# A change to a kernel

A Trainium2 kernel in Tile. Each change is traced through the code before it is run; then its result is given, and at the end why.

## The inputs

From the reference program:

~~~python
kernel_name = 'mk_gnn_ffn_d2_gnn_r16_4c6610'
~~~

The reference program's inputs, by name, type and shape:

~~~text
x: float32 [3125, 256]
src: int32 [103125]
dst: int32 [103125]
L0_gnn_W1: float32 [256, 256]
L0_gnn_al1: float32 [256]
L0_gnn_ar1: float32 [256]
L0_gnn_b1: float32 [256]
L0_gnn_W2: float32 [256, 256]
L0_gnn_al2: float32 [256]
L0_gnn_ar2: float32 [256]
L0_gnn_b2: float32 [256]
L0_gnn_W3: float32 [256, 256]
L0_gnn_al3: float32 [256]
L0_gnn_ar3: float32 [256]
L0_gnn_b3: float32 [256]
L0_ffn_gate_w: float32 [256, 16]
L0_ffn_gate_b: float32 [16]
L0_ffn_w1: float32 [16, 256, 512]
L0_ffn_w2: float32 [16, 256, 512]
L0_ffn_w3: float32 [16, 512, 256]
L1_gnn_W: float32 [256, 256]
L1_gnn_M: float32 [256, 256]
L1_ffn_W1: float32 [256, 1024]
L1_ffn_b1: float32 [1024]
L1_ffn_Wg: float32 [1024, 8]
L1_ffn_bg: float32 [8]
L1_ffn_Wd: float32 [8, 1024, 256]
L1_ffn_bd: float32 [8, 256]
~~~

## The kernel

This version passes the check below. Parts that the changes do not touch are left out, as marked.

~~~python
from contextlib import ExitStack
import math
import concourse.bass as bass
import concourse.tile as tile
from concourse import mybir
from concourse.bass import ds
from concourse.masks import make_identity
from concourse._compat import with_exitstack
F32 = mybir.dt.float32
F16 = mybir.dt.float16
BF16 = mybir.dt.bfloat16
I32 = mybir.dt.int32
# ... lines 13 to 15 left out
OP = mybir.AluOpType
AX = mybir.AxisListType
PSUM = bass.MemoryType.PSUM
DRAM = bass.MemoryType.DRAM
P = 128
N = 3125
NT = 25
LAST = N - (NT - 1) * P
NP = NT * P
D = 256
# ... lines 26 to 44 left out
    with tc.tile_pool(name="edges", bufs=1) as ep, \
# ... lines 46 to 50 left out
        key = ep.tile([EP, ET], F32, name="key")
# ... lines 52 to 60 left out
        with tc.tile_pool(name="eps", bufs=2, space=PSUM) as pp:
# ... lines 62 to 117 left out
        with tc.tile_pool(name="oh", bufs=2) as op_, \
             tc.tile_pool(name="ctb", bufs=2) as cp, \
             tc.tile_pool(name="acc", bufs=1, space=PSUM) as ap_, \
# ... lines 121 to 129 left out
                    acc = ap_.tile([P, 4, 512], F32, name="acc")
# ... lines 131 to 176 left out
    with tc.tile_pool(name="ln", bufs=1) as one, tc.tile_pool(name="lnw", bufs=3) as wp, \
# ... lines 178 to 194 left out
    ps = pp.tile([P, D], F32, name="ps_m")
# ... lines 196 to 199 left out
    for j, to in enumerate((el, er)):
# ... lines 201 to 206 left out
    at = wp.tile([P, n, e], F32, name="fm_at")
    nc.vector.tensor_tensor(at, p, m[:, :, None].to_broadcast([P, n, e]), op=OP.is_equal)
    places = iota[:, None, :].to_broadcast([P, n, e])
    nc.vector.tensor_tensor(at, at, places, op=OP.mult)
    i = wp.tile([P, n], F32, name="fm_i")
    nc.vector.tensor_reduce(i, at, AX.X, OP.min)
    hot = wp.tile([P, n, e], F32, name="fm_hot")
# ... lines 214 to 226 left out
    with tc.tile_pool(name="gw", bufs=1) as cp, tc.tile_pool(name="gh", bufs=2) as hp:
# ... lines 228 to 242 left out
        with tc.tile_pool(name="g0", bufs=1) as p0, tc.tile_pool(name="g0w", bufs=2) as wp, \
# ... lines 244 to 250 left out
        with tc.tile_pool(name="gr", bufs=1) as rp, tc.tile_pool(name="gb", bufs=2) as bp, \
# ... lines 252 to 280 left out
                    acc = op_.tile([P, D + 1], F32, name="acc")
# ... lines 282 to 312 left out
    with tc.tile_pool(name="e1", bufs=1) as cp, tc.tile_pool(name="ew", bufs=2) as ep, \
# ... lines 314 to 319 left out
        with tc.tile_pool(name="egw", bufs=2) as wp, tc.tile_pool(name="egp", bufs=1, space=PSUM) as pp:
# ... lines 321 to 338 left out
        with tc.tile_pool(name="ep1", bufs=3, space=PSUM) as pp, \
# ... lines 340 to 368 left out
def sum_layer(tc, x, xnT, ct, w, m):
    nc = tc.nc
    with tc.tile_pool(name="s1", bufs=1) as cp, tc.tile_pool(name="sb", bufs=3) as bp, \
# ... lines 372 to 404 left out
    row = cp.tile([nh, P], F32, name="t_b1r")
    nc.scalar.dma_start(row, b1.rearrange("(k p) -> k p", p=P))
    col = cp.tile([P, nh], F32, name="t_b1")
    with tc.tile_pool(name="tp0", bufs=1, space=PSUM) as pp:
        ps = pp.tile([P, nh], F32, name="ps_b1")
# ... lines 410 to 412 left out
def top1_layer(tc, x, xnT, iota, weights, out):
# ... lines 414 to 416 left out
    with tc.tile_pool(name="th", bufs=2) as hp, tc.tile_pool(name="ts", bufs=2) as wp, \
         tc.tile_pool(name="tph", bufs=2, space=PSUM) as pp, \
         tc.tile_pool(name="tpg", bufs=2, space=PSUM) as pg, \
# ... lines 420 to 455 left out
SUBS = NX0 * (CAP0 - EACH * P) // SHARE
BETWEEN = 5
CAP1 = 1024
SLOTS = (N + NX1 * (P - 1)) // P
# ... lines 460 to 464 left out
def counters(tc, cp):
    nc = tc.nc
    before = cp.tile([P, P], BF16, name="before")
    nc.gpsimd.memset(before, 1.0)
    nc.gpsimd.affine_select(before, before, pattern=[[1, P]], compare_op=OP.is_gt, fill=0.0, base=0,
                            channel_multiplier=-1)
    every = cp.tile([P, P], BF16, name="every")
    nc.gpsimd.memset(every, 1.0)
    return before, every
def table(nc, pool, behind, func):
    one = pool.tile([P, 1], F32, name="table")
    nc.scalar.activation(one, behind[:, 0:1], func, scale=0.0, bias=1.0)
def keep_warm(nc, ps, held, rows, times):
    for _ in range(times):
        nc.tensor.matmul(ps, held, rows, start=True, stop=True)
def independent(tc, group, made):
    tc.declare_no_dep(made.ins, group=group, reason="rows of different tokens")
    tc.add_to_no_dep_group(group, made.ins)
class Router:
    def __init__(self, tc, cp, ident, eps, iota, count, rows, sums, gate_w, gate_b, table):
        nc = self.nc = tc.nc
        self.table = table
        self.tc, self.ident, self.eps, self.iota, self.rows, self.sums = tc, ident, eps, iota, rows, sums
        self.before, self.every = count
        self.gw = cp.tile([P, KD, NX0], F32, name="gate_w")
        nc.sync.dma_start(self.gw, gate_w.rearrange("(k p) e -> p k e", p=P))
        self.gb = cp.tile([P, NX0], F32, name="gate_b")
        nc.sync.dma_start(self.gb, spread(gate_b, NX0))
        spare = cp.tile([P, D], F32, name="spare")
        nc.gpsimd.memset(spare, 0.0)
        for q in range(0, CAP0, P):
            nc.sync.dma_start(sums[NP + q:NP + q + P], spare)
        self.real = cp.tile([P, NT], F32, name="real")
        nc.gpsimd.memset(self.real, 1.0)
        nc.gpsimd.affine_select(self.real, self.real, pattern=[[-P, NT]], compare_op=OP.is_gt, fill=0.0, base=N,
# ... lines 500 to 502 left out
        self.pre = cp.tile([P, NT + 1, NX0], BF16, name="pre0")
# ... lines 504 to 510 left out
    def group(self, wp, rp, pp, x, t0, n):
        tc, nc = self.tc, self.nc
        tiles = range(t0, t0 + n)
        mv = wp.tile([P, n, 2], F32, name="g_mv")
        rstd = wp.tile([P, 2, n], F32, name="g_rstd")
        own = []
# ... lines 517 to 526 left out
        def gate():
            pz = pp.tile([P, n, NX0], F32, name="ps_z")
            for i, t in enumerate(tiles):
                row = rp.tile([P, ROW0], F32, name="row")
# ... lines 531 to 541 left out
        def send():
# ... lines 543 to 548 left out
            if t0 + n == NT - 1:
                table(nc, wp, m2, AF.Sqrt)
            nc.vector.tensor_scalar(wt[:, 0], m2, 1.0, None, op0=OP.add)
            nc.vector.reciprocal(wt[:, 0], wt[:, 0])
            nc.vector.tensor_tensor(wt[:, 1], m2, wt[:, 0], op=OP.mult)
            sel = wp.tile([P, n, NX0], BF16, name="g_sel")
            both = wp.tile([P, n, NX0], F32, name="g_both")
            nc.vector.tensor_tensor(both, hot1, hot2, op=OP.add)
            nc.vector.tensor_tensor(sel, both, self.real[:, t0:t0 + n, None].to_broadcast([P, n, NX0]), op=OP.mult)
            for i, t in enumerate(tiles):
                nc.vector.tensor_tensor(self.pre[:, t + 1], self.pre[:, t], sel[:, i], op=OP.add)
            rank = pp.tile([P, n, NX0], F32, name="ps_z")
            nc.tensor.matmul(rank, self.before, sel, start=True, stop=False)
            nc.tensor.matmul(rank, self.every, self.pre[:, t0:t0 + n], start=False, stop=True)
            place = wp.tile([P, n, NX0], F32, name="g_place")
            nc.vector.tensor_tensor(place, rank, self.first[:, None, :].to_broadcast([P, n, NX0]), op=OP.add)
            to = wp.tile([P, 2, n], I32, name="g_to")
            for j, hot in enumerate((hot1, hot2)):
                nc.vector.tensor_tensor(hot, hot, place, op=OP.mult)
                tf = wp.tile([P, n], F32, name="g_tf")
                nc.vector.tensor_reduce(tf, hot, AX.X, OP.add)
                nc.vector.tensor_tensor(to[:, j], tf, self.off[:, t0:t0 + n], op=OP.add)
            for i, t in enumerate(tiles):
                other = rp.tile([P, ROW0], F32, name="row2")
# ... lines 573 to 580 left out
    def finish(self, cp, pp, over):
# ... lines 582 to 589 left out
        own = cp.tile([1, NX0], F32, name="more_own")
# ... lines 591 to 595 left out
        table = self.table
# ... lines 597 to 599 left out
        last = cp.tile([1, SUBS], F32, name="more_last")
        nc.gpsimd.iota(last, pattern=[[0, SUBS // 2], [SHARE, 2]], base=NX0 * NP, channel_multiplier=0,
                       allow_small_or_imprecise_dtypes=True)
# ... lines 603 to 615 left out
def routed_experts(tc, x, room, ident, rows, sums, places, w1, w2, w3, load):
# ... lines 617 to 619 left out
    with tc.tile_pool(name="rw", bufs=3) as ep, tc.tile_pool(name="rx", bufs=2) as xp, \
         tc.tile_pool(name="rs", bufs=2) as sp, tc.tile_pool(name="ry", bufs=3) as yp, \
# ... lines 622 to 637 left out
        def fetch(e, behind):
            a = ep.tile([P, KD, HID0], F32, name="w1")
            b = ep.tile([P, KD, HID0], F32, name="w2")
            o = op_.tile([P, nh, D], F32, name="w3")
            if 0 < e < 3:
                for to in (a, b, o):
                    nc.gpsimd.tensor_copy(to[:, 0, 0:1], behind)
            dma = (nc.sync if 0 < e < 3 else nc.scalar).dma_start
            dma(a, w1[e].rearrange("(k p) h -> p k h", p=P))
            dma(b, w2[e].rearrange("(k p) h -> p k h", p=P))
            dma(o, w3[e].rearrange("(k p) f -> p k f", p=P))
            return a, b, o
# ... lines 650 to 757 left out
def routed_top1(tc, x, xnT, ident, iota, count, weights, rows, out, over):
    nc = tc.nc
    before, every = count
    (a, b1, (g, fold), gb), (d, bd) = weights
    nh = HID1 // P
    with tc.tile_pool(name="u1", bufs=1) as cp:
# ... lines 764 to 769 left out
        real = cp.tile([P, NT], F32, name="real")
        nc.gpsimd.memset(real, 1.0)
        nc.gpsimd.affine_select(real, real, pattern=[[-P, NT]], compare_op=OP.is_gt, fill=0.0, base=N,
                                channel_multiplier=-1)
        off = cp.tile([P, NT], F32, name="off")
        nc.vector.tensor_scalar(off, real, -float(NX1 * NP), float(NX1 * NP), op0=OP.mult, op1=OP.add)
        pre = cp.tile([P, NT + 1, NX1], BF16, name="pre")
        nc.vector.memset(pre[:, 0], 0.0)
        table = cp.tile([1, 2, SLOTS], I32, name="table")
        warm = cp.tile([P, P], F32, name="warm")
        nc.gpsimd.memset(warm, 0.0)
        rest = cp.tile([1, 1], I32, name="rest")
        end = cp.tile([1, 4, 2 * NX1], F32, name="end")
        nc.vector.memset(end, 0.0)
        with tc.tile_pool(name="uh", bufs=2) as hp, tc.tile_pool(name="uw", bufs=2) as wp, \
# ... lines 785 to 813 left out
                sel = wp.tile([P, nt, NX1], BF16, name="sel")
# ... lines 815 to 825 left out
                to = wp.tile([P, nt], I32, name="to")
# ... lines 827 to 833 left out
                    row = rp.tile([P, ROW1], F32, name="row")
# ... lines 835 to 912 left out
        def pools(stack, bufs):
            return [stack.enter_context(tc.tile_pool(name=name, bufs=b, **kw)) for name, b, kw in (
# ... lines 915 to 921 left out
PAIR = 2 * P
GROUPS = [(c, min(PAIR, N - c)) for c in range(0, N, PAIR)]
# ... lines 924 to 926 left out
FINISH = [(0, 20), (2, 16), (4, 4), (5, 16)]
TERMS = 18
EARLIER = 16
# ... lines 930 to 949 stand in the diff
    w, al, ar, b = layers[i]
    we = cp.tile([P, KD, D + 2], F32, name="we")
    at = cp.tile([P, 2, D], F32, name="wa")
    bt = cp.tile([P, D], F32, name="wb")
    if behind is not None:
        for to in (we[:, 0], at[:, 0], at[:, 1], bt):
            nc.gpsimd.tensor_copy(to[:, 0:1], behind)
    nc.sync.dma_start(at[:, 0], spread(al, D))
    nc.sync.dma_start(at[:, 1], spread(ar, D))
    nc.sync.dma_start(we[:, :, :D], w.rearrange("(k p) f -> p k f", p=P))
    def products(behind=None):
        nc.sync.dma_start(bt, spread(b, D))
        junk = one.tile([P, D], F32, name="wjunk")
        if behind is not None:
            nc.vector.tensor_copy(junk[:, 0:1], behind)
        for k in range(KD):
            for j in range(2):
                nc.vector.scalar_tensor_tensor(junk, we[:, k, :D], 1.0, at[:, j], op0=OP.mult, op1=OP.mult,
                                               accum_out=we[:, k, D + j:D + j + 1])
    return we, bt, products
# ... lines 970 to 972 left out
def block(big, d=D):
    return big.tile([P, NT * ROW], F32, name="big")[:, :NT * d].rearrange("p (t d) -> p t d", d=d)
class Sources:
    def __init__(self, tc, big, small):
        self.nc = tc.nc
        self.h = block(big, ROW)
        self.rho = self.h[:, :, D + 1]
        self.lr = small.tile([P, 2, NT], F32, name="lr")
        for to in (self.h[:, NT - 1], self.lr[:, :, NT - 1]):
            self.nc.gpsimd.memset(to, 0.0)
    def put(self, pp, t, r, xTs, w, at=()):
        self.keep(t, r, self.multiply(pp, r, xTs, w, at))
    def multiply(self, pp, r, xTs, w, at=()):
        nc, pss = self.nc, []
        for i, xT in enumerate(xTs):
            ps = at[i] if i < len(at) else pp.tile([P, D + 2], F32, name="ps_m")
            for k in range(KD):
                nc.tensor.matmul(ps[:r], xT[:, k], w[:, k], start=(k == 0), stop=(k == KD - 1))
            pss.append(ps)
        return pss
    def keep(self, t, r, pss):
        nc, n = self.nc, len(pss)
        for i, ps in enumerate(pss):
            nc.vector.tensor_scalar(self.lr[:r, :, t + i], ps[:r, D:], -HELD, HELD, op0=OP.max, op1=OP.min)
        nc.scalar.activation(self.h[:r, t:t + n, D], self.lr[:r, 0, t:t + n], AF.Exp, scale=0.2)
        nc.scalar.activation(self.rho[:r, t:t + n], self.lr[:r, 0, t:t + n], AF.Exp, scale=0.8)
        for i, ps in enumerate(pss):
            nc.scalar.activation(self.h[:r, t + i, :D], ps[:r, :D], AF.Copy, scale=self.h[:r, t + i, D:D + 1])
def dense_attention(tc, dram, counts, x_in, big, ident, eps, layers, src, dst, rows, high, make_router, over, count):
    nc = tc.nc
    with tc.tile_pool(name="dw", bufs=1) as cp, tc.tile_pool(name="dwl", bufs=2) as wl, \
# ... lines 1004 to 1006 left out
        with tc.tile_pool(name="dp", bufs=6) as pmp, tc.tile_pool(name="ds", bufs=2) as sp, \
             tc.tile_pool(name="dpa", bufs=2, space=PSUM) as ap_, \
# ... lines 1009 to 1038 left out
            turned = ap_.tile([P, 2, CHUNK], F32, name="acc")
            made = ap_.tile([P, 2, CHUNK], F32, name="acc")
# ... lines 1041 to 1064 left out
            for a, (c, n) in enumerate(GROUPS):
# ... lines 1066 to 1073 left out
                later = turn(a + 1) if a + 1 < len(GROUPS) else None
# ... lines 1075 to 1078 left out
            def terms(now, a):
                c, n = GROUPS[a]
                ps = pp.tile([P, PAIR], F32, name="ps_m")
                for q in range(0, n, P):
                    nc.tensor.transpose(ps[:, q:q + P], now.lr[:, 1, (c + q) // P:(c + q) // P + 1].to_broadcast([P, P]),
                                        ident)
                tau = sp.tile([P, PAIR], F32, name="tau")
                nc.scalar.activation(tau[:, :n], ps[:, :n], AF.Exp, scale=-0.8)
                return tau
            def onward_steps(at, y, t, r, name, nxt, w, save):
                held = {}
                def turn():
                    ps = pp.tile([P, KD, P], F32, name="ps_m")
                    for k in range(KD):
                        nc.tensor.transpose(ps[:, k, :r], y()[:r, k * P:(k + 1) * P], ident[:r, :r])
                    yT = held["yT"] = sp.tile([P, KD, P], F32, name=name)
                    nc.scalar.activation(yT[:, :, :r], ps[:, :, :r], AF.Relu)
                def multiply():
                    ps, = nxt.multiply(pp, r, [held["yT"][:, :, :r]], w)
                    raw = raws[0].tile([P, D + 2], F32, name="raw", bufs=2)
                    nc.scalar.copy(raw[:r], ps[:r])
                    held["ps"] = [raw]
# ... lines 1101 to 1117 stand in the diff
                    zp = third.enter_context(tc.tile_pool(name="rop", bufs=1, space=PSUM))
# ... lines 1119 to 1147 stand in the diff
                    ahead = list(pairs[a + 1]) if i == 0 and a + 1 < len(GROUPS) else []
                    ready = []
                    tau = tau_next or terms(now, a)
                    acc = ap_.tile([P, 2, CHUNK], F32, name="acc")
                    rest = []
                    if last:
                        for q, t, r in tiles:
                            xi = sp.tile([P, D], F32, name=f"y{q // P}")
                            nc.sync.dma_start(xi[:r], x_in[t * P:t * P + r])
# ... lines 1157 to 1168 stand in the diff
                            locator.find(FIND.index((a, s)) + 1, kp, tau[:, 0:1])
                        later.sort(key=lambda e: e[0])
                        while later and later[0][0] <= s:
                            later.pop(0)[1]()
                        if n <= P // 2:
                            if s % SOME == 0:
                                m = min(SOME, NT - s)
                                few = sp.tile([P, SOME, n], F32, name="few")
                                nc.vector.tensor_tensor(few[:, :m], tau[:, None, :n].to_broadcast([P, m, n]),
                                                        now.rho[:, s:s + m, None].to_broadcast([P, m, n]), op=OP.max)
                                nc.vector.tensor_tensor(few[:, :m], few[:, :m], edges[:, s:s + m, :n], op=OP.mult)
                            at = s % 2 * (P // 2)
# ... lines 1181 to 1190 stand in the diff
                        while ready and ready[0][0] <= s:
# ... lines 1192 to 1202 stand in the diff
                            now_apart.pop(0)[1]()
# ... lines 1204 to 1210 stand in the diff
                            ready.append((s + 2, ahead.pop(0)))
                    def divide(tiles=tiles, acc=acc, rest=rest, b=bt_i, last=last):
                        col = sp.tile([P, 2], F32, name="col")
                        nt, r0 = len(tiles), tiles[0][2]
# ... lines 1215 to 1224 left out
                        for j, (q, t, r) in enumerate(tiles):
                            if last:
                                to, add = y_out[:r, t], rest[j][:r]
                            else:
                                y = sp.tile([P, D], F32, name=f"y{j}")
                                rest.append(y)
                                to, add = y[:r], b[:r]
# ... lines 1232 to 1268 stand in the diff
                what()
            router.finish(wp, zp, over)
            ps = pp.tile([4, P], F32, name="ps_m")
# ... lines 1272 to 1274 left out
            ps = pp.tile([1, 4], F32, name="ps_m")
# ... lines 1276 to 1291 left out
        ps = pp.tile([P, KD, P], F32, name="ps_n")
# ... lines 1293 to 1295 left out
def dense_sum(tc, x, xnT, counts, ws, wm, ident, eps, total):
    nc = tc.nc
    with tc.tile_pool(name="s1", bufs=1) as cp, tc.tile_pool(name="sb", bufs=4) as bp, \
# ... lines 1299 to 1303 left out
        for t0, n in PIECES:
            normalised(nc, yp, tp, x, t0, n, xnT, ident, eps)
            for t in range(t0, t0 + n):
                ps = mp.tile([P, D], F32, name="ps_m")
# ... lines 1308 to 1311 left out
        later = []
# ... lines 1313 to 1316 left out
            acc = po.tile([P, 2, 2, D], F32, name="acc")
# ... lines 1318 to 1338 left out
        row = cp.tile([P, 1], F32, name="seen_row")
# ... lines 1340 to 1342 left out
        ps = mp.tile([1, 1], F32, name="ps_m")
        nc.tensor.matmul(ps, row, ones, start=True, stop=True)
# ... lines 1345 to 1365 left out
    col = cp.tile([P, nh], F32, name="t_b1")
# ... lines 1367 to 1374 left out
WIN = 5
BATCH = 8
HALF = BATCH // 2
TW = 2
# ... lines 1379 to 1381 left out
ER = 25
# ... lines 1383 to 1393 left out
        self.ident = ident
        self.room, self.used = room, 7 * NT * PAIR
        self.low = cp.tile([P, BATCHES, BATCH * TW, 2], F16, name="low")
        self.key = cp.tile([P, BATCHES, BATCH * TW, 2], F16, name="key")
        self.low32 = cp.tile([P, BATCHES, ACT_OH], F32, name="low32")
        for to in (self.low, self.key):
            nc.gpsimd.memset(to[:, BATCHES - 1], 0.0)
        rows = E // (NHEAD * ER)
        whole = self.take(NHEAD * ER, I32)
# ... lines 1403 to 1420 left out
        self.edges = [self.take(2 * RE, I32).rearrange("p (u e) -> p u e", u=2) for _ in range(PARTS)]
        self.work = [self.take(P * TW, F32) for _ in range(3)]
        self.whole = [self.take(P * TW, I32) for _ in range(2)]
        self.less, self.rows = less, rows
        def find(j, pp, behind=None):
# ... lines 1426 to 1457 left out
        at = self.used
        self.used += -(-size // 4) * 4
        return self.room[:, at:at + size].bitcast(dtype)
    def finish(self, j, pp, behind=None):
# ... lines 1462 to 1477 left out
        for of, to in ((low, self.low), (rel, self.key)):
            ps = pp.tile([P, TW, P], F32, name="ps_m")
# ... lines 1480 to 1487 left out
class Counter:
    def __init__(self, tc, cp, op, at, counts):
        nc = self.nc = tc.nc
        self.low, self.low32, self.key, self.op, self.counts = at.low, at.low32, at.key, op, counts
# ... lines 1492 to 1497 left out
        self.made = {}
        end = GROUPS[-1][1]
        nc.gpsimd.memset(counts_of(counts, len(GROUPS) - 1)[:, :, end:end + end % 2], 0.0)
    def make(self, batch, act, behind=None):
        nc, op = self.nc, self.op
        tiles = TW * min(BATCH, N // WIN - batch * BATCH)
# ... lines 1504 to 1513 left out
        for to, iota, of, i in ((ohk, self.iota_k, self.key, 0), (ohs, self.iota_s, self.low, act)):
# ... lines 1515 to 1520 left out
        self.made[batch] = ohs, ohk
# ... lines 1522 to 1533 left out
    def keep(self, acc, d0, m):
        nc, end = self.nc, d0 + m * WIN
        cut = min(end, (d0 // PAIR + 1) * PAIR)
        whole, part = divmod(cut - d0, WIN)
        to = counts_of(self.counts, d0 // PAIR)
# ... lines 1539 to 1543 left out
        if cut < end:
            over = counts_of(self.counts, d0 // PAIR + 1)
            rest = (WIN - part) % WIN
            if rest:
                nc.scalar.copy(over[:, :, :rest], acc[:, whole, :, part:])
            after = m - whole - (1 if rest else 0)
            if after:
                nc.scalar.copy(over[:, :, rest:rest + after * WIN].rearrange("p s (u d) -> p u s d", u=after),
                               acc[:, m - after:m])
# ... lines 1553 to 1567 stand in the diff
        self.hot = at.take(FEW * P, F32).rearrange("p (t j) -> p t j", j=P)
        small = self.small = self.cp.tile([P, 32], F32, name="apart_small")
        one, base, cnt, pair = small[:, 0:1], small[:, 1:2], small[:, 2:8], small[:, 8:18]
        nc.gpsimd.memset(one, 1.0)
        nc.vector.tensor_scalar(rel[w], at.edges[0][w, 0], at.mine[w, 0:1], None, op0=OP.subtract)
        for r in range(WIN + 1):
            nc.vector.scalar_tensor_tensor(junk[w], rel[w], float(r), one[w].to_broadcast([PW, RE]), op0=OP.is_lt,
# ... lines 1575 to 1582 left out
    def rank(self, pp, numbers):
        nc, small = self.nc, self.small
        heavy, upto = (small[:, 18 + j * FEW // 2:18 + (j + 1) * FEW // 2].bitcast(BF16) for j in range(2))
# ... lines 1586 to 1590 left out
        ps = pp.tile([P, FEW], F32, name="ps_m")
        nc.tensor.matmul(ps, self.before, heavy, start=True, stop=False)
        nc.tensor.matmul(ps, self.every, upto, start=False, stop=True)
        yield
        far = small[:, 24:24 + FEW]
        nc.vector.tensor_scalar(far, heavy, -float(2 * P * FEW), float(2 * P * FEW), op0=OP.mult, op1=OP.add)
        nc.vector.tensor_tensor(self.key, ps, far, op=OP.add)
        nc.vector.tensor_scalar(far, ps, float(P - 1), None, op0=OP.is_gt)
        much = self.top[:, 3:4]
        nc.vector.tensor_reduce(much, far, AX.X, OP.max)
        nc.vector.tensor_reduce(far[:, 0:1], self.ends[:, :FEW, 1], AX.X, OP.max)
        nc.vector.scalar_tensor_tensor(much, far[:, 0:1], float(OWN + HEAVY), much, op0=OP.is_gt, op1=OP.max)
# ... lines 1603 to 1610 stand in the diff
        self.numbers = numbers
        self.hots(self.hot)
        rest = small[:, :2 * FEW].rearrange("p (t u) -> p t u", u=2)
        nc.vector.tensor_scalar(rest[:, :, 0], self.ends[:, :FEW, 0], float(OWN), None, op0=OP.add)
        nc.vector.tensor_scalar(rest[:, :, 1], self.ends[:, :FEW, 1], -float(OWN), None, op0=OP.add)
        yield
        ps = pp.tile([P, 2], F32, name="ps_m")
        for t in range(FEW):
            nc.tensor.matmul(ps, self.hot[:, t], rest[:, t], start=(t == 0), stop=(t == FEW - 1))
        yield
# ... lines 1621 to 1710 stand in the diff
    empty0 = cp.tile([P, CAP0 // P, ROW0], F32, name="empty0")
    nc.gpsimd.memset(empty0, 0.0)
    nc.gpsimd.iota(empty0[:, :, D], pattern=[[P, CAP0 // P]], base=SPARE, channel_multiplier=1,
                   allow_small_or_imprecise_dtypes=True)
    empty1 = cp.tile([P, ROW1], F32, name="empty1")
    nc.gpsimd.memset(empty1, 0.0)
    nc.gpsimd.iota(empty1[:, HID1 + D:HID1 + D + 1], pattern=[[0, 1]], base=SPARE, channel_multiplier=1,
                   allow_small_or_imprecise_dtypes=True)
    to = [(rows0[e * NP:e * NP + CAP0].rearrange("(q p) f -> p q f", p=P), empty0) for e in range(NX0)]
    for e in range(NX1):
        for h in (0, CAP1 // 2):
            to.append((rows1[e * NP + h:e * NP + h + CAP1 // 2].rearrange("(q p) f -> p q f", p=P),
                       empty1[:, None, :].to_broadcast([P, CAP1 // 2 // P, ROW1])))
    to.append((rows1[NX1 * NP:], empty1))
    to.append((rows0[NX0 * NP:], empty0[:, 0]))
    return [lambda o=o, i=i: nc.sync.dma_start(o, i) for o, i in to], [empty0[:, 0, 0:1], empty1[:, 0:1]]
@with_exitstack
def routed(ctx: ExitStack, tc: tile.TileContext, i: dict, out: bass.AP, over):
    nc = tc.nc
    const = ctx.enter_context(tc.tile_pool(name="const", bufs=1))
    dram = ctx.enter_context(tc.tile_pool(name="dram", bufs=1, space=DRAM))
# ... lines 1732 to 1734 left out
    rows = dram.tile([NX1 * NP + P, ROW1], F32, name="rows1")
    sums = dram.tile([NP + CAP0, D], F32, name="sums0")
    layers = [[i[f"L0_gnn_{n}{j}"] for n in ("W", "al", "ar", "b")] for j in (1, 2, 3)]
    big = ctx.enter_context(tc.tile_pool(name="big", bufs=2))
    early = ctx.enter_context(tc.tile_pool(name="early", bufs=1))
    more = early.tile([1, 3, SUBS], I32, name="more")
    with tc.tile_pool(name="counts", bufs=1) as kp:
# ... lines 1742 to 1745 left out
        with tc.tile_pool(name="s0", bufs=1) as sp:
# ... lines 1747 to 1828 left out
~~~

## The check

Each version is built for the chip and then run in the instruction-level simulator with its race detector on. The run must end, and the outputs must be finite and agree with the reference within bounds. A version can fail by a data race, a semaphore race, a deadlock, NaN or inf, wrong values, a read of memory that it has not written, or a refusal by the build. The simulator fills memory that was never written with NaN and refuses most reads of bytes that still belong to an earlier tile. Tile gives a tile its slot at its first write; tiles of one tag take their slots in the order in which the code first writes them, while other ready work may be reordered; a deadlock over slots is found when the kernel is built.

## Change 1, to the kernel above

~~~diff
--- before.py
+++ after.py
@@ -930,20 +930,18 @@
 EARLY = 8
 SOME = 6
 ROW = D + 2
-APART = 2
-FEW = 2 * APART
+SKIP = [0, 2, 1]
+FEW = 4
 OWN = 38
 HEAVY = 20
-SLOTS_OF = [(FEW, HEAVY)] + [(t, OWN) for t in range(FEW)]
 BATCH_OF = 4
-BATCHES_OF = [(t, k, min(BATCH_OF, n - k)) for t, n in SLOTS_OF for k in range(0, n, BATCH_OF)]
-RING = 5
-LANDED = 19.0
+RANK = [(5, 0), (5, 4), (5, 6), (5, 9), (5, 14), (5, 17), (6, 8)]
 FETCH = 11
-BEGIN = 0
-RANK = [(5, 0), (5, 4), (5, 6), (5, 9), (5, 14), (5, 17), (6, 8)]
-EVERY = 1.31
-STEP, LAST_STEP = 0.976, 0.25
+RING = [0, 5, 3]
+LANDED = [0.0, 19.0, 22.0]
+EVERY = [0.0, 1.31, 1.9]
+STEP = [0.0, 0.976, 1.0]
+LAST_STEP = 0.25
 HELD = 64.0
 def attention_weights(tc, cp, one, layers, i, behind=None):
     nc = tc.nc
@@ -1101,17 +1099,27 @@
                 def keep():
                     nxt.keep(t, r, held["ps"])
                     if save:
-                        save.save(nxt, t, r)
+                        save(nxt, t, r)
                 return [(at, turn), (at + 1, multiply), (at + 4, keep)]
             third = ExitStack()
             later = []
             tau_next = None
             now_step = [0]
-            raws, soon = [None], []
+            raws, soon, stays = [None], [], []
             fills = []
             for i in range(3):
                 last = i == 2
                 bt_i = bt
+                if last:
+                    nxt, we_n = None, None
+                else:
+                    nxt = Sources(tc, big, small)
+                    we_n, bt, products = attention_weights(tc, wl, cp, layers, i + 1, now.rho[:, NT - 1:])
+                    products()
+                apart_now, now_apart, fixed = SKIP[i] > 0, [], i == 1
+                if apart_now and not stays:
+                    stays.append(tc.tile_pool(name="hk", bufs=1))
+                    apart.stay(third.enter_context(stays[0]), pp)
                 if last:
                     wp = third.enter_context(tc.tile_pool(name="ro", bufs=2))
                     rp = third.enter_context(tc.tile_pool(name="ror", bufs=4))
@@ -1119,29 +1127,38 @@
                     router = make_router(third.enter_context(tc.tile_pool(name="roc", bufs=1)))
                     y_out = block(big)
                     nc.gpsimd.memset(y_out[:, NT - 1], 0.0)
-                    nxt, we_n = None, None
-                else:
-                    nxt = Sources(tc, big, small)
-                    we_n, bt, products = attention_weights(tc, wl, cp, layers, i + 1, now.rho[:, NT - 1:])
-                    products()
-                apart_now, now_apart = i == 1, []
+                hold, hq = ExitStack(), None
                 if apart_now:
-                    hold = ExitStack()
                     hp = hold.enter_context(tc.tile_pool(name="hp", bufs=1))
                     raws[0] = hp
-                    hq = hold.enter_context(tc.tile_pool(name="hq", bufs=1, space=PSUM))
-                    def finished(t, acc, b=bt_i, nxt=nxt, w=we_n):
+                    if fixed:
+                        hq = hold.enter_context(tc.tile_pool(name="hq", bufs=1, space=PSUM))
+                    def finished(t, acc, b=bt_i, nxt=nxt, w=we_n, i=i, hp=hp):
                         col = hp.tile([P, 1], F32, name="apart_col", bufs=2)
-                        nc.vector.tensor_scalar(col, acc[:, D:], 1e-30, None, op0=OP.max)
-                        nc.vector.reciprocal(col, col)
-                        nc.vector.scalar_tensor_tensor(acc[:, :D], acc[:, :D], col, b, op0=OP.mult, op1=OP.add)
-                        soon.extend(onward_steps(now_step[0] + 1, lambda: acc, t, P, "yT1", nxt, w, None))
-                    now_apart += apart.events(finished)
+                        apart.pinned(lambda: nc.vector.tensor_scalar(col, acc[:, D:], 1e-30, None, op0=OP.max))
+                        apart.pinned(lambda: nc.vector.reciprocal(col, col))
+                        to, add = (acc[:, :D], b) if i < 2 else (y_out[:, t], y_out[:, t])
+                        apart.pinned(lambda: nc.vector.scalar_tensor_tensor(to, acc[:, :D], col, add, op0=OP.mult,
+                                                                            op1=OP.add))
+                        if i < 2:
+                            soon.extend(onward_steps(now_step[0] + 1, lambda: acc, t, P, "yT1", nxt, w,
+                                                     lambda *of: apart.save(of[0], i + 1, *of[1:])))
+                        elif t % 2:
+                            steps = router.group(wp, rp, zp, y_out, t - 1, 2)
+                            start = now_step[0] + 1
+                            start += max(0, 15 - start % NT) if start % NT < 18 else NT + 15 - start % NT
+                            soon.extend(zip((start, start + 2, start + 5), steps))
+                    now_apart += apart.events(i, hq, finished)
+                    if last:
+                        for t in range(2 * SKIP[i]):
+                            nc.sync.dma_start(y_out[:, t], x_in[t * P:(t + 1) * P])
+                            nc.gpsimd.tensor_tensor(y_out[:, t], y_out[:, t], bt_i, op=OP.add)
                 order = ExitStack()
-                if apart_now:
+                if fixed:
                     order.enter_context(tc.manual_schedule())
+                apart.last = [] if apart_now and not fixed else None
                 for a, (c, n) in enumerate(GROUPS):
-                    if apart_now and a < APART:
+                    if a < SKIP[i]:
                         continue
                     tiles = [(q, (c + q) // P, min(P, n - q)) for q in range(0, n, P)]
                     edges = counts_of(counts, a)
@@ -1157,12 +1174,12 @@
                             nc.gpsimd.tensor_tensor(xi[:r], xi[:r], bt_i[:r], op=OP.add)
                             rest.append(xi)
                     for s in range(NT):
-                        now_step[0] = (a - APART) * NT + s
-                        if s == (EARLIER if apart_now else TERMS):
+                        now_step[0] = (a - SKIP[i]) * NT + s
+                        if s == (EARLIER if fixed else TERMS):
                             if a + 1 < len(GROUPS):
                                 tau_next = terms(now, a + 1)
                             else:
-                                tau_next = None if last else terms(nxt, 0 if apart_now else APART)
+                                tau_next = None if last else terms(nxt, SKIP[i + 1])
                         if i == 0 and (a, s) in FINISH:
                             locator.finish(FINISH.index((a, s)) + 1, pp)
                         if i == 0 and (a, s) in FIND:
@@ -1181,10 +1198,11 @@
                             nc.tensor.matmul(acc[at:at + n, 0, :D + 1], few[:, s % SOME], now.h[:, s, :D + 1], start=(s < 2),
                                              stop=(s >= NT - 2))
                         else:
-                            of = (s + FEW) % NT if last and a == 0 else s
+                            of = (s + (2 * SKIP[i - 1] if i and a == SKIP[i] else 0)) % NT
                             pm = pmp.tile([P, PAIR], F32, name="pm")
-                            nc.vector.scalar_tensor_tensor(pm[:, :n], tau[:, :n], now.rho[:, of:of + 1],
-                                                           edges[:, of, :n], op0=OP.max, op1=OP.mult)
+                            apart.pinned(lambda: nc.vector.scalar_tensor_tensor(
+                                pm[:, :n], tau[:, :n], now.rho[:, of:of + 1], edges[:, of, :n], op0=OP.max,
+                                op1=OP.mult))
                             for j, (q, t, r) in enumerate(tiles):
                                 nc.tensor.matmul(acc[:r, j, :D + 1], pm[:, q:q + r], now.h[:, of, :D + 1], start=(s == 0),
                                                  stop=(s == NT - 1))
@@ -1192,11 +1210,9 @@
                             counter.add(kp, ready.pop(0)[1])
                         if i == 0 and (a, s) in prepare:
                             prepare[a, s]()
-                        if apart_now and (a, s) == (APART, BEGIN):
-                            apart.begin(hp, hq, pp, now.lr)
-                        if apart_now and (a, s) == (APART, FETCH):
-                            for b in range(RING):
-                                apart.fetch(b)
+                        if apart_now and (a, s) == (SKIP[i], FETCH):
+                            apart.begin(i, hp, pp, now.lr)
+                        soon.sort(key=lambda e: e[0])
                         while soon and soon[0][0] <= now_step[0]:
                             soon.pop(0)[1]()
                         while now_apart and now_apart[0][0] <= now_step[0]:
@@ -1204,7 +1220,7 @@
                         if s == 2 and fills:
                             for e in empties:
                                 nc.gpsimd.tensor_scalar(e, tau[:, 0:1], 0.0, None, op0=OP.mult)
-                        if s % 8 == 2 and fills:
+                        if s % 6 == 2 and fills:
                             fills.pop(0)()
                         if ahead and s % 3 == 0:
                             counter.make(ahead[0], ACT_OH, tau[:, 0:1] if a == 0 and s < 6 else None)
@@ -1232,37 +1248,36 @@
                             nc.vector.scalar_tensor_tensor(to, acc[:r, j, :D], col[:r, j:j + 1], add, op0=OP.mult,
                                                            op1=OP.add)
                     later = [(at - NT, what) for at, what in later]
-                    sooner = 2 if a == len(GROUPS) - 2 else 5 if i == 0 and a == len(GROUPS) - 1 else 0
+                    sooner = 2 if a == len(GROUPS) - 2 else 5 if not last and a == len(GROUPS) - 1 else 0
                     later.append((8 - sooner, divide))
                     if last:
                         norm, gate, send = router.group(wp, rp, zp, y_out, tiles[0][1], len(tiles))
                         later += [(9 - sooner, norm), (11 - sooner, gate), (14 - sooner, send)]
                     for j, (q, t, r) in enumerate(tiles if not last else []):
-                        def onward(j=j, t=t, r=r, rest=rest, nxt=nxt, w=we_n, save=(i == 0)):
+                        def onward(j=j, t=t, r=r, rest=rest, nxt=nxt, w=we_n, i=i):
                             ps = pp.tile([P, KD, P], F32, name="ps_m")
                             for k in range(KD):
                                 nc.tensor.transpose(ps[:, k, :r], rest[j][:r, k * P:(k + 1) * P], ident[:r, :r])
                             yT = sp.tile([P, KD, P], F32, name=f"yT{j}")
                             nc.scalar.activation(yT[:, :, :r], ps[:, :, :r], AF.Relu)
                             nxt.put(pp, t, r, [yT[:, :, :r]], w)
-                            if save:
-                                apart.save(nxt, t, r)
-                        if a < len(GROUPS) - 1 if apart_now else sooner == 5:
+                            apart.save(nxt, i + 1, t, r)
+                        if i == 1 - (a == len(GROUPS) - 1):
                             later += onward_steps(10 + 3 * j - sooner, lambda j=j, rest=rest: rest[j], t, r, f"yT{j}", nxt, we_n,
-                                                  None if apart_now else apart)
+                                                  lambda *of, i=i: apart.save(of[0], i + 1, *of[1:]))
                         else:
-                            later.append((10 + 3 * j, onward))
+                            later.append((10 + 3 * j - sooner, onward))
                     if i == 0 and a == 1:
-                        fills, empties = spare_rows(tc, cp, *rows)
+                        fills, empties = spare_rows(tc, lp, *rows)
                 if i == 0:
                     first.close()
                 for _, what in now_apart:
                     what()
                 for _, what in soon:
                     what()
+                soon.clear()
                 order.close()
-                if apart_now:
-                    hold.close()
+                hold.close()
                 nc.vector.tensor_reduce(top[:, i:i + 1], now.lr, AX.XY, OP.max, apply_absolute_value=True)
                 now = nxt
             for _, what in later:
@@ -1553,15 +1568,25 @@
 class Apart:
     def __init__(self, tc, cp, dram, locator, before, every, ident, top):
         nc = self.nc = tc.nc
+        self.tc = tc
         self.cp, self.dram, self.locator, self.ident, self.top = cp, dram, locator, ident, top
         self.before, self.every = before, every
         self.ends = cp.tile([P, FEW + 1, 2], F32, name="ends")
         self.key = cp.tile([P, FEW], F32, name="heavy_key")
-        self.width = sum(n for _, n in SLOTS_OF)
+        self.width = HEAVY + FEW * OWN
         self.who = cp.tile([P, self.width], I32, name="apart_who")
-        self.table = dram.tile([N, ROW], F32, name="apart_rows")
-    def save(self, sources, t, r):
-        self.nc.sync.dma_start(self.table[t * P:t * P + r], sources.h[:r, t])
+        self.tables = [dram.tile([N, ROW], F32, name=f"apart_rows{i}") if SKIP[i] else None for i in range(3)]
+        self.last = None
+    def pinned(self, what):
+        if self.last is None:
+            return what()
+        with self.tc.issue_after(self.last[0]) if self.last else ExitStack():
+            made = what()
+        self.last[:] = [made.ins]
+        return made
+    def save(self, sources, i, t, r):
+        if SKIP[i]:
+            self.nc.sync.dma_start(self.tables[i][t * P:t * P + r], sources.h[:r, t])
     def bounds(self):
         nc, at, w = self.nc, self.locator, slice(0, PW)
         rel, junk = (at.take(RE, F32) for _ in range(2))
@@ -1603,8 +1628,10 @@
         nc.vector.tensor_scalar(much, much, 2.0 * LIMIT, None, op0=OP.mult)
         yield
         yield from self.collect(pp, numbers)
-    def hots(self, to):
-        for t in range(FEW):
+    def span(self, t):
+        return (0, HEAVY) if t == FEW else (HEAVY + t * OWN, OWN)
+    def hots(self, to, few=FEW):
+        for t in range(few):
             self.nc.vector.tensor_scalar(to[:, t], self.numbers, self.key[:, t:t + 1], None, op0=OP.is_equal)
     def collect(self, pp, numbers):
         nc, small = self.nc, self.small
@@ -1621,90 +1648,100 @@
         nc.vector.tensor_copy(self.ends[:, FEW], ps)
         at = small[:, 8:8 + FEW + 1].bitcast(I32)
         nc.vector.tensor_copy(at, self.ends[:, :, 0])
-        c = 0
-        for t, n in SLOTS_OF:
+        for t in range(FEW + 1):
+            c, n = self.span(t)
             nc.gpsimd.indirect_dma_start(
                 out=self.who[:, c:c + n], out_offset=None, in_=self.locator.padded.rearrange("(e o) -> e o", o=1),
                 in_offset=bass.IndirectOffsetOnAxis(ap=at[:, t:t + 1], axis=0), bounds_check=E, oob_is_err=False)
-            c += n
         yield
         nc.vector.tensor_scalar(self.who, self.who, 0, N - 1, op0=OP.max, op1=OP.min)
-    def begin(self, hp, hq, pp, lr):
+    def stay(self, hk, pp):
         nc = self.nc
-        self.hp, self.hq = hp, hq
-        numbers = hp.tile([P, P], F32, name="numbers")
+        numbers = self.numbers = hk.tile([P, P], F32, name="numbers")
         nc.gpsimd.iota(numbers, pattern=[[1, P]], base=0, channel_multiplier=0, allow_small_or_imprecise_dtypes=True)
-        self.numbers = numbers
-        hot = hp.tile([P, BATCH_OF, ROW], F32, name="apart_row", bufs=RING)
+        self.back = hk.tile([P, FEW, P], F32, name="hotT")
+        self.real = hk.tile([P, self.width], F32, name="apart_real")
+        for t in range(FEW + 1):
+            c, n = self.span(t)
+            nc.vector.tensor_scalar(self.real[:, c:c + n], numbers[:, :n], self.ends[:, t, 1:2], None, op0=OP.is_lt)
+        self.stayed = False
+    def begin(self, i, hp, pp, lr):
+        nc = self.nc
+        self.hp, self.pp, self.i = hp, pp, i
+        few = 2 * SKIP[i]
+        hot = hp.tile([P, BATCH_OF, ROW], F32, name="apart_row", bufs=RING[i])
         hot = hot.rearrange("p j f -> p (j f)")[:, :FEW * P].rearrange("p (t j) -> p t j", j=P)
         self.hots(hot)
-        self.back = hp.tile([P, FEW, P], F32, name="hotT")
-        ps = pp.tile([P, FEW, P], F32, name="ps_m")
-        for t in range(FEW):
-            nc.tensor.transpose(ps[:, t], hot[:, t], self.ident)
-        nc.scalar.copy(self.back, ps)
+        if not self.stayed:
+            ps = pp.tile([P, FEW, P], F32, name="ps_m")
+            for t in range(FEW):
+                nc.tensor.transpose(ps[:, t], hot[:, t], self.ident)
+            nc.scalar.copy(self.back, ps)
+            self.stayed = True
         self.tau = hp.tile([P, FEW + 1], F32, name="apart_tau")
         nc.scalar.activation(self.tau[:, :FEW], lr[:, 1, :FEW], AF.Exp, scale=-0.8)
         ps = pp.tile([P, 1], F32, name="ps_m")
         for t in range(FEW):
             nc.tensor.matmul(ps, hot[:, t], self.tau[:, t:t + 1], start=(t == 0), stop=(t == FEW - 1))
         nc.scalar.copy(self.tau[:, FEW:], ps)
-        self.real = hp.tile([P, self.width], F32, name="apart_real")
-        c = 0
-        for t, n in SLOTS_OF:
-            nc.vector.tensor_scalar(self.real[:, c:c + n], numbers[:, :n], self.ends[:, t, 1:2], None, op0=OP.is_lt)
-            c += n
         self.ring = {}
+        self.batches = [(t, k, min(BATCH_OF, self.span(t)[1] - k)) for t in [FEW] + list(range(few))
+                        for k in range(0, self.span(t)[1], BATCH_OF)]
+        for b in range(RING[i]):
+            self.fetch(b)
     def fetch(self, b):
         nc = self.nc
-        row = self.hp.tile([P, BATCH_OF, ROW], F32, name="apart_row", bufs=RING)
-        q = sum(m for _, _, m in BATCHES_OF[:b])
-        for j in range(BATCHES_OF[b][2]):
+        row = self.hp.tile([P, BATCH_OF, ROW], F32, name="apart_row", bufs=RING[self.i])
+        t, k, m = self.batches[b]
+        q = self.span(t)[0] + k
+        for j in range(m):
             nc.gpsimd.indirect_dma_start(
-                out=row[:, j], out_offset=None, in_=self.table[:, :],
+                out=row[:, j], out_offset=None, in_=self.tables[self.i][:, :],
                 in_offset=bass.IndirectOffsetOnAxis(ap=self.who[:, q + j:q + j + 1], axis=0))
         self.ring[b] = row
-    def events(self, finished):
+    def events(self, i, hq, finished):
         nc, made = self.nc, []
         state = {}
         def at(q):
-            time, whole = LANDED + EVERY * q, STEP * NT * (len(GROUPS) - 1 - APART)
-            return math.ceil(time / STEP if time < whole else whole / STEP + (time - whole) / LAST_STEP)
+            time, whole = LANDED[i] + EVERY[i] * q, STEP[i] * NT * (len(GROUPS) - 1 - SKIP[i])
+            return math.ceil(time / STEP[i] if time < whole else whole / STEP[i] + (time - whole) / LAST_STEP)
         def batch(b, t, q, m):
             row = state["row"] = self.ring.pop(b)
             co = state["co"] = self.hp.tile([P, BATCH_OF], F32, name="apart_co", bufs=2)
-            nc.vector.scalar_tensor_tensor(co[:, :m], row[:, :m, D + 1], self.tau[:, t:t + 1], self.real[:, q:q + m],
-                                           op0=OP.max, op1=OP.mult)
+            self.pinned(lambda: nc.vector.scalar_tensor_tensor(
+                co[:, :m], row[:, :m, D + 1], self.tau[:, t:t + 1], self.real[:, q:q + m], op0=OP.max, op1=OP.mult))
         def slot(j, first):
             row, co = state["row"], state["co"]
             if first:
                 state["acc"] = self.hp.tile([P, D + 1], F32, name="apart_acc", bufs=2)
-                nc.vector.tensor_scalar(state["acc"], row[:, j, :D + 1], co[:, j:j + 1], None, op0=OP.mult)
+                self.pinned(lambda: nc.vector.tensor_scalar(state["acc"], row[:, j, :D + 1], co[:, j:j + 1], None,
+                                                            op0=OP.mult))
             else:
-                nc.vector.scalar_tensor_tensor(state["acc"], row[:, j, :D + 1], co[:, j:j + 1], state["acc"],
-                                               op0=OP.mult, op1=OP.add)
+                self.pinned(lambda: nc.vector.scalar_tensor_tensor(
+                    state["acc"], row[:, j, :D + 1], co[:, j:j + 1], state["acc"], op0=OP.mult, op1=OP.add))
         def expand(t):
-            ps = state["ps"] = self.hq.tile([P, D + 1], F32, name="apart_ps")
+            ps = state["ps"] = hq.tile([P, D + 1], F32, name="apart_ps") if hq else \
+                self.pp.tile([P, D + 1], F32, name="ps_m")
             nc.tensor.matmul(ps, self.back[:, t], state["heavy"], start=True, stop=True)
         def gather(t):
             acc = state["acc"]
-            nc.vector.tensor_tensor(acc, acc, state["ps"], op=OP.add)
+            self.pinned(lambda: nc.vector.tensor_tensor(acc, acc, state["ps"], op=OP.add))
             finished(t, acc)
         q = 0
-        for b, (t, k, m) in enumerate(BATCHES_OF):
-            made.append((at(q + m), lambda b=b, t=t, q=q, m=m: batch(b, t, q, m)))
+        for b, (t, k, m) in enumerate((t, k, min(BATCH_OF, self.span(t)[1] - k)) for t in [FEW] + list(range(2 * SKIP[i]))
+                                      for k in range(0, self.span(t)[1], BATCH_OF)):
+            own, ends = self.span(t)[0] + k, k + m == self.span(t)[1]
+            made.append((at(q + m), lambda b=b, t=t, own=own, m=m: batch(b, t, own, m)))
             for j in range(m):
                 made.append((at(q + m + j), lambda j=j, first=(k + j == 0): slot(j, first)))
-            if b + RING < len(BATCHES_OF):
-                made.append((at(q + m + m - 1), lambda b=b: self.fetch(b + RING)))
+            made.append((at(q + 2 * m - 1), lambda b=b: b + RING[i] < len(self.batches) and self.fetch(b + RING[i])))
             if t < FEW and k == 20:
-                made.append((at(q + m + m - 1), lambda t=t: expand(t)))
+                made.append((at(q + 2 * m - 1), lambda t=t: expand(t)))
             q += m
-            if k + m == dict(SLOTS_OF)[t]:
-                if t == FEW:
-                    made.append((at(q + m - 1), lambda: state.update(heavy=state["acc"])))
-                else:
-                    made.append((at(q + m - 1), lambda t=t: gather(t)))
+            if ends and t == FEW:
+                made.append((at(q + m - 1), lambda: state.update(heavy=state["acc"])))
+            elif ends:
+                made.append((at(q + m - 1), lambda t=t: gather(t)))
         return made
 def spare_rows(tc, cp, rows0, rows1):
     nc = tc.nc
~~~

### Trace

1. The diff, in its order.
   - Constants: `APART`, `BATCHES_OF`, `SLOTS_OF` and `BEGIN` go. `SKIP = [0, 2, 1]` and per-layer `RING`, `LANDED`, `EVERY`, `STEP` come.
   - `onward_steps`: `save` becomes a callable.
   - Layer prologue: `Sources` and weights move ahead of the router. New pool `hk` is entered on `third`; `hp` opens in layers 1 and 2, `hq` only in layer 1.
   - `finished` gains a last-layer branch that writes `y_out[:, t]` and calls `router.group(..., t - 1, 2)`. `y_out[:, 0:2]` is preloaded by DMA.
   - Group loop: it skips `a < SKIP[i]`, rotates `of`, pins the `pm` writes, and begins and fetches at step 11.
   - `fills` pop on `s % 6`, and `spare_rows` uses `lp`.
   - `Apart`: three tables, `pinned`, `span`, `stay`, and `begin`/`fetch`/`events` per layer. `ps_m` serves when `hq` is None.

2. Group counts. N = 3125 and PAIR = 256 give 12 full groups plus one of 53 rows, so `GROUPS` has 13 entries and tile 24 is the last. Layer 0 runs a = 0..12, layer 1 runs a = 2..12, and layer 2 runs a = 1..12. The old code ran layer 2 from a = 0. Tiles 0 and 1 of layer 2 now come only from `Apart`.

3. Are the rows of `tables[2]` all saved before the gather? Tiles 4..23 save through `onward_steps` in layer 1 with `i + 1 = 2`. Tiles 0..3 save through `finished`, whose `i=i` is bound to 1, and `soon` is drained before layer 1 ends. Tile 24 uses `onward` at 10 - 5 = 5 in layer 2, group 1. `begin` stands at `(SKIP[i], FETCH)` = (1, 11), after it in the code. Every save precedes every indirect read of the same DRAM tile, and Tile tracks that dependency. Closed.

4. Is `raws[0]` a live pool when `multiply` runs? For i = 0 the condition `i == 1 - (a == len(GROUPS) - 1)` is true only for a = 12, and those steps run in layer 1 after `raws[0] = hp`. For i = 1 it holds for a = 2..11, which finish before layer 1 ends. Layer 2 makes no such steps. Closed.

5. Batch indices. In layer 2, `few` = 2, so the batches are the heavy slot (20 in 5 batches), then tiles 0 and 1 (38 each in 10 batches, the last with m = 2): 96 slots and 25 batches. `own = span(t)[0] + k` gives heavy 0..19, tile 0 at 20..57 and tile 1 at 58..95. `who` and `real` have width 20 + 4·38 = 172. In bounds. `stay` writes `real` for all five t, and `back` is written in layer 1's `begin`, since `stayed` starts False. Layer 2 reuses both from `hk`, which stays open on `third`. Closed.

6. Can the pins make a cycle? `pinned` hangs each Vector instruction behind the previous pinned one in code order, so the pins alone follow a valid order. `expand` holds one `ps_m` slot from the batch k = 20 until `gather`, while `terms` needs another. With one slot that would block; the buffer count of `pp` is on a left-out line. Not decided here.

7. The last-layer arithmetic. `nc.sync.dma_start(y_out[:, t], x_in[...])` and the `bt_i` addition write `y_out[:, 0:2]`. Then `scalar_tensor_tensor(to, acc[:, :D], col, add)` with both `to` and `add` equal to `y_out[:, t]` computes acc·col + (x + b), the same form as `rest[j]` in the ordinary path. The operands are SBUF fp32. Closed.

8. When does each router group run? Ordinary group a = 1 (t0 = 2, n = 2) appends `(14 - sooner, send)` with `sooner` = 0, so it runs at a = 2, s = 14, which is `now_step` 25 + 14 = 39. The group of tiles 0 and 1 is created only when `finished(1, acc)` runs. The last `gather` is at about LANDED 22 + 1.9·(96 - 1 or so) ≈ 202, with `STEP[2]` = 1.0. The threshold is `whole` = 25·(13 - 1 - 1) = 275, so the first branch applies and the step is about 203. Its `send` comes at `start + 5`, later still. Ten or so groups have their `send` traced by then. Tiles 0 and 1 therefore go last-but-few rather than first.

9. Does `send` depend on the order of groups? It writes `nc.vector.tensor_tensor(self.pre[:, t + 1], self.pre[:, t], sel[:, i], op=OP.add)`. It also reads `self.pre[:, t0:t0 + n]` in `nc.tensor.matmul(rank, self.every, self.pre[:, t0:t0 + n], start=False, stop=True)`. With t0 = 2 first, the Vector instruction reads `pre[:, 2]`. The only printed writer of `pre[:, 2]` is `send` for t = 1, in the group at step 8. In the old order t0 = 0 came first and wrote `pre[:, 1]` and `pre[:, 2]`. The diff has no hunk inside `Router`.

10. Could the unseen initialisation save this? Lines 504 to 510 follow the creation of `pre0` and are left out. The sister code in `routed_top1` does `nc.vector.memset(pre[:, 0], 0.0)`, one column only. If that is the form here, `pre[:, 2]` holds no data of this tile when it is read. The tile lies in pool `roc`, entered in layer 2 after earlier pools such as those of `first` have closed, so the bytes may be a former tile's or never written.
   If the whole tile were cleared instead, group 2..3 would rank its tokens from 0 at each expert. The later group 0..1 would do the same from `pre[:, 0]`, giving duplicate `place` values and overwritten rows. `pre[:, NT]` would also miss tiles 0 and 1. That is finite but wrong. Neither case is right.

11. Would Tile reorder the late `send` ahead of the early one? It tracks hazards in the order traced: the read of `pre[:, 2]` comes first and the write second, which is a WAR edge. The write stays behind the read, so the failure holds on every schedule.

12. Remaining places. `fills` pops at s = 2, 8, 14, 20, up to four a group. Its tiles now live in `lp`, whose scope is left out. The SBUF total of layer 2 (`apart_row` 3·4·258·4 = 12384 bytes per partition beside the router pools) cannot be formed from the printed lines.

13. Weighing. The certain fault is the running count `pre` in the router: layer 2 starts at tile 2, and `pre[:, 2]` is read at about step 39 with its writer traced only past step 200. The forecast is a read of bytes not written for this tile. Wrong values come second, if the hidden line clears all of `pre`. A refusal for space or a slot deadlock at build is possible but not shown.

Verdict before the run: it reads memory that it has not written, or goes out of bounds (chance of passing: 4 in 100).

### Result

The version read memory that it had not written, or went out of bounds.

~~~text
RuntimeError: Attempt to read data for sbuf tensor pre0_7529 (id: 1125) accessed memory that's potentially conflicting with
  - apart_row_7113 (line 1694, id: 1049)
~~~

## Trying a fix

Step 9 found this: `pre0_7529` is `self.pre`, read at `pre[:, 2]` before its writer. `apart_row_7113`, from line 1694 in `fetch`, is likely layer 1's closed ring underneath. The running count needs columns in order of `send`, leaving the group order changed.

~~~diff
--- before.py
+++ after.py
@@ -502,4 +502,5 @@
         nc.vector.tensor_scalar(self.off, self.real, -float(NX0 * NP), float(NX0 * NP), op0=OP.mult, op1=OP.add)
         self.pre = cp.tile([P, NT + 1, NX0], BF16, name="pre0")
+        self.tallied = 0
         nc.gpsimd.memset(self.pre[:, 0], 0.0)
         self.first = cp.tile([P, NX0], F32, name="first0")
@@ -556,9 +557,11 @@
             nc.vector.tensor_tensor(both, hot1, hot2, op=OP.add)
             nc.vector.tensor_tensor(sel, both, self.real[:, t0:t0 + n, None].to_broadcast([P, n, NX0]), op=OP.mult)
-            for i, t in enumerate(tiles):
-                nc.vector.tensor_tensor(self.pre[:, t + 1], self.pre[:, t], sel[:, i], op=OP.add)
+            f0 = self.tallied
+            self.tallied += n
+            for i in range(n):
+                nc.vector.tensor_tensor(self.pre[:, f0 + i + 1], self.pre[:, f0 + i], sel[:, i], op=OP.add)
             rank = pp.tile([P, n, NX0], F32, name="ps_z")
             nc.tensor.matmul(rank, self.before, sel, start=True, stop=False)
-            nc.tensor.matmul(rank, self.every, self.pre[:, t0:t0 + n], start=False, stop=True)
+            nc.tensor.matmul(rank, self.every, self.pre[:, f0:f0 + n], start=False, stop=True)
             place = wp.tile([P, n, NX0], F32, name="g_place")
             nc.vector.tensor_tensor(place, rank, self.first[:, None, :].to_broadcast([P, n, NX0]), op=OP.add)
~~~

The first `send` now starts at column 0, likely cleared in the left-out lines, and each later one continues from the column just written. Twelve pairs and one single tile end at column NT, which `finish` likely reads as the total. Ranks stay distinct, while `real` and `off` still go by tile. No tile grows. The remaining risk is a left-out line tied to tile order, or a second fault in layer 2 that the early stop hid. Chance of passing: 80 in 100.

The patched version passed the check.

The pass confirms that a count kept in order of `send` leaves no read of unwritten bytes; the patched version was not run on a chip. The patch cures the fault: columns follow the groups as traced, and no overlap or part of the change is given up. The try took the clearing of column 0 for a guess at left-out lines, but the patch's own context prints it: `nc.gpsimd.memset(self.pre[:, 0], 0.0)`. That the ring underneath is layer 1's is inferred from the printed pools, since layer 2's own `hp` is open beside `roc`. The total that `finish` reads stays a guess at left-out lines.

## Why change 1 failed

The rule comes from the code: each `send` continues from a column of `pre`, so the clear or an earlier `send` must have put there the count of all groups sent before it. Before the change layer 2 ran from a = 0, so tile order and send order agreed, and every column had its writer before its reader.

On a chip (not run) the stale bytes would enter `rank`, then `place` and the scatter offsets in `to`, so by the code the harm is real.

The trace in hindsight. The trace's forecast was right, and step 9 decided it.

Step 1 is false in "three tables": `SKIP[0]` is 0, so `self.tables` holds `None` and two DRAM tiles. Step 8 is false in three numbers. "≈ 202" and "about 203": the last `gather` is at(96 + 2 − 1), 22 + 1.9·97 = 206.3, so step 207; its group starts at 215 and its `send` is at 220. "Ten or so groups have their `send` traced by then": sends stand at 25a + 14, so a = 1 to 8, eight groups, precede step 220.

Step 10 rested on left-out initialisation; the patch's context now prints a clear of column 0 alone. The message names no column, but a read of `pre0` met another tile's bytes, so `pre` was not cleared whole and its wrong-values branch did not occur. The first run reached the simulator, so the slot deadlock doubt of step 6 and the space doubt of step 12 are closed for the build.

To carry over. When a change moves some tiles out of their usual order, check every running count indexed by tile number: find which step writes each column and whether every read that needs that count comes after the write.
